# A change to a kernel

A Trainium2 kernel in raw Bass. Each change is traced through the code before it is run; then its result is given, and at the end why.

## The inputs

From the reference program:

~~~python
kernel_name = 'mk_flamingo_gated_d2_seqx_r4_74d05b'
~~~

The reference program's inputs, by name, type and shape:

~~~text
x: float32 [8, 256, 256]
ctx_512: float32 [8, 120, 128]
g_xattn: float32 [2]
g_ffn: float32 [2]
L0_xattn_Wq: float32 [256, 256]
L0_xattn_bq: float32 [256]
L0_xattn_Wk: float32 [128, 256]
L0_xattn_bk: float32 [256]
L0_xattn_Wv: float32 [128, 256]
L0_xattn_bv: float32 [256]
L0_ffn_gate_w: float32 [12, 256]
L0_ffn_expert_bias: float32 [12]
L0_ffn_w1: float32 [8, 512, 256]
L0_ffn_w2: float32 [8, 256, 512]
L1_xattn_Wq: float32 [256, 256]
L1_xattn_bq: float32 [256]
L1_xattn_Wk: float32 [128, 256]
L1_xattn_bk: float32 [256]
L1_xattn_Wv: float32 [128, 256]
L1_xattn_bv: float32 [256]
L1_xattn_Wo: float32 [256, 256]
L1_xattn_bo: float32 [256]
L1_ffn_weight: float32 [256, 256]
L1_ffn_bias: float32 [256]
~~~

## The kernel

This version passes the check below. Parts that the changes do not touch are left out, as marked.

~~~python
import itertools
from contextlib import ExitStack
import concourse.bass as bass
import numpy as np
from concourse import mybir
ALU = mybir.AluOpType
ACT = mybir.ActivationFunctionType
AX = mybir.AxisListType.X
F32, F32R, BF16, F16, I32 = (mybir.dt.float32, mybir.dt.float32r, mybir.dt.bfloat16, mybir.dt.float16,
                             mybir.dt.int32)
P = 128
B, S, D = 8, 256, 256
LK = 120
U = S // P
TILES = B * U
XP = D + 2
KP = LK + 12
VP = D + 12
C = D // P
E_ALL, E_FFN, FF = 12, 8, 512
# ... lines 21 to 26 left out
BLOCKS = 2 * TILES + E_FFN - 1
PAIRS = (BLOCKS + 1) // 2
Y_ROWS, ZEROS = 1 + 2 * TILES * P + 2 * P, 4 * CHUNK
HEADS, DK = 16, 16
NB = 4
# ... lines 32 to 57 left out
def build(nc, x, ctxT, wq0T, wk0, wv0, bq0, bk0, bv0, gateT, gbias, wmoe, wq1, wk1, wv1, wo1,
          bq1, bk1, bv1, bo1, wfT, bf, gains, c_ident, c_tri, c_count, c_token, c_head, out):
    ctx = ExitStack()
    with ctx:
        HB = B // 2 * LK
        def sb(name, shape, dt=F32, stack=ctx):
            return stack.enter_context(nc.sbuf_tensor(name, shape, dt))
        def sem(name):
            return ctx.enter_context(nc.semaphore(name))
        two = [ctx.enter_context(nc.psum_tensor(f"two{i}", [P, 1024], F32)) for i in range(4)]
        bank = [two[i // 2][:, i % 2 * 512:i % 2 * 512 + 512] for i in range(8)]
# ... lines 69 to 113 left out
        wq1_sb = sb("wq1_sb", [P, C, D])
        bo1_sb = sb("bo1_sb", [2, D])
# ... lines 116 to 127 left out
        before = sb("before", [P, E_FFN + 1, E_FFN + 1], F32, con)
# ... lines 129 to 135 left out
        lim2 = sb("lim2", [P, BLOCKS + 4], F32, con)
# ... lines 137 to 159 left out
        prob = sb("prob", [P, 2, U * LK], F32, att)
# ... lines 161 to 170 left out
        first = sb("first", [P, 2, E_FFN + 1], F32, rt)
# ... lines 172 to 182 left out
        onecol = sb("onecol", [P, TILES, BLOCKS, 2], F16, rt)
        tokcol = sb("tokcol", [P, TILES, BLOCKS, 2], F16, rt)
        cmp = sb("cmp", [P, BLOCKS + 4, 2 * E_FFN], F32, rt)
        blk = sb("blk", [P, BLOCKS + 4], F32, rt)
        blks = sb("blks", [P, 2, PAIRS], F32, rt)
        spare = sb("spare", [P, 2], F32, rt)
        second = sb("second", [P, BLOCKS], F32, rt)
        unused = sb("unused", [P, BLOCKS], F32, rt)
# ... lines 191 to 197 left out
        th = sb("th", [P, FF], F32, ex_)
        gate = sb("gate", [P, 2, FF], F32, ex_)
        gh = sb("gh", [P, 2, FF], F32R, ex_)
        gl = sb("gl", [P, 2, FF], F32R, ex_)
# ... lines 202 to 206 left out
        kpart = sb("kpart", [P, 2, C * LK])
        pad0 = sb("pad0", [P, 2 * XP - 2 * C * LK])
# ... lines 209 to 215 stand in the diff
        ql = sb("ql", [P, 2, C, S], F32R)
        xT2 = sb("xT2", [P, C, S])
# ... lines 218 to 226 left out
        xn_sb = sb("xn_sb", [P, TILES * D])
        one2 = sb("one2", [2, P], F32R)
# ... lines 229 to 237 stand in the diff
        mean3 = sb("mean3", [P, 2, U, 2])
        var3 = sb("var3", [P, 2, U])
# ... lines 240 to 246 stand in the diff
        rsum2 = sb("rsum2", [P, C, HEADS])
        att_o = sb("att_o", [P, C, U, P])
        oT = sb("oT", [P, C, S])
        amx = sb("amx", [P, B + 2])
# ... lines 251 to 260 left out
        sxn = sb("sxn", [P, P], F32R)
        zf = sb("zf", [P, 2, 2 * D], BF16)
# ... lines 263 to 270 stand in the diff
        (merge_pe, merge_act, merge_dve, kq_done, kq_ok, v0_done, v0_ok) = sems(
            "merge_pe merge_act merge_dve kq_done kq_ok v0_done v0_ok")
# ... lines 273 to 275 left out
        (xT_done, xT_copied, spread_ok, scores_done, max_done, exp_done, probT_done, probT_copied, pv_done, x1_done,
         gsum_done, gate_ok0, wvT_done, wvT_kept, wvg_done, vg_ok, var0_ok, rstd0_ok, var1_ok, rstd1_ok) = sems(
# ... lines 278 to 280 left out
        split_h, split_l = sems("split_h split_l")
        (pairs_ok, rank_done, dif_ok, ex_ok, onerow_ok, onerow_used, slots_done, slots_kept, blocks_kept, goals_kept, iota_ok, zeroed) = sems(
            "pairs_ok rank_done dif_ok ex_ok onerow_ok onerow_used slots_done slots_kept blocks_kept goals_kept iota_ok "
            "zeroed")
        (xq_ok, xgT_done, xh_ok, xl_ok, h_done, th_ok, gate_ok, g_done, gh_ok, gl_ok, y_done, y_kept) = sems(
            "xq_ok xgT_done xh_ok xl_ok h_done th_ok gate_ok g_done gh_ok gl_ok y_done y_kept")
        (x2_ok, st2_ok, var2_ok, rstd2_ok, xn2_ok, xt_done, xt_ok, q_done, q_ok, ql_ok, kp_ok, know_ok, v_ok,
         sel_ok, s_done, max_ok, nmx_ok, nt_done, nmT_ok, st_done, e_ok, pv_done2, vT_ok, w_done, o_ok, ot_done, oT_ok,
         bo_ok, bv_done, wo_done, x3_ok, var3_ok, rstd3_ok, xn3_ok, amax_ok, vT_last, xc3_last, rowmax_ok,
         y_first) = sems(
            "x2_ok st2_ok var2_ok rstd2_ok xn2_ok xt_done xt_ok q_done q_ok ql_ok kp_ok know_ok v_ok sel_ok "
            "s_done max_ok nmx_ok nt_done nmT_ok st_done e_ok pv_done2 vT_ok w_done o_ok ot_done oT_ok bo_ok bv_done wo_done "
            "x3_ok var3_ok rstd3_ok xn3_ok amax_ok vT_last xc3_last rowmax_ok "
            "y_first")
        (red_ok, red_done, scale_ok, scale2_ok, one2_ok, sxn_ok, wf8_ok, ym_ok, yf_ok, yt_ok, y8_done, y8T_ok, acc_done,
         zf_ok, of_ok) = sems(
# ... lines 297 to 331 left out
        X_LOADS = ((0, 1), (1, 4), (4, 6), (6, 8))
        def x_load(b):
            return next(k for k, (lo, hi) in enumerate(X_LOADS) if lo <= b < hi)
        def x_here(eng, b):
            lo, hi = X_LOADS[x_load(b)]
            eng.wait_ge(x_in[x_load(b)], 16 * (hi - lo))
# ... lines 338 to 372 left out
        def _(sp):
            xv = x.rearrange("(b p u) n -> p b u n", p=P, u=U)
            x4 = x_sb[:].rearrange("p (b u n) -> p b u n", b=B, u=U)[:, :, :, 0:D]
            sp.dma_start(ctxT_sb[:], ctxT).then_inc(ctx_in, 16)
            sp.dma_start(x4[:, 0], xv[:, 0]).then_inc(x_in[0], 16)
            sp.dma_start(gate_sb[:, :, 0:E_ALL], gateT).then_inc(gate_in, 16)
            sp.dma_start(gbias_sb[:], gbias.partition_broadcast(P)).then_inc(gate_in, 16)
            sp.wait_ge(wq_in, 32)
# ... lines 381 to 383 left out
            for m in range(LOADS):
# ... lines 385 to 392 left out
                if m == 0:
                    for b in range(4, B):
                        sp.dma_start(x4[:, b], xv[:, b]).then_inc(x_in[x_load(b)], 16)
                    for dst, src in late:
                        sp.dma_start(dst, src).then_inc(con_in, 16)
                    sp.dma_start(bv1_sb[:], bv1.rearrange("o (c p) -> p (o c)", p=P),
                                 allow_slow_non_contiguous=True).then_inc(con_in, 16)
            sp.dma_start(wf_sb[:], wfT).then_inc(wf_in, 16)
# ... lines 401 to 406 left out
            for dst, src in ((wq1_sb, wq1), (bq1_sb, bq1), (wo1_sb, wo1)):
                sp.dma_start(dst[:], src).then_inc(l1_in, 16)
            sp.dma_start(bo1_sb[:], bo1.partition_broadcast(2)).then_inc(l1_in, 16)
# ... lines 410 to 414 left out
            sp.wait_ge(y_done, BLOCKS)
            sp.dma_start(bf_sb[:], bf.partition_broadcast(3)).then_inc(wf_in, 16)
            for k in range(2):
                sp.wait_ge(y_stored[k], 16 * ((BLOCKS + 1 - k) // 2))
# ... lines 419 to 428 left out
        def _(pool):
            pool.dma_start(ident[:], c_ident).then_inc(id_in, 16)
            pool.dma_start(gains_sb[:], gains.partition_broadcast(P)).then_inc(cst_in, 16)
            pool.dma_start(tri[:], c_tri).then_inc(cst_in, 16)
            pool.dma_start(count[:], c_count).then_inc(cst_in, 16)
            pool.dma_start(token[:], c_token).then_inc(cst_in, 16)
            pool.dma_start(kmask[:], c_head).then_inc(cst_in, 16)
# ... lines 436 to 446 left out
            def root0(k):
                lo, hi = ROOTS0[k]
# ... lines 449 to 451 left out
                pool.tensor_tensor(std0[:, lo:hi, :], var0[:, lo:hi, :], rstd0[:, lo:hi, :], ALU.mult).then_inc(rstd0_ok, 1)
            def root1(k):
                lo, hi = ROOTS1[k]
# ... lines 455 to 460 left out
            def low(n):
                pool.wait_ge(split_h, n + 1)
                c = cols(n, CHUNK)
                pool.tensor_tensor(wl[:, c], wl[:, c].bitcast(F32), wh[:, c], ALU.subtract).then_inc(split_l, 1)
# ... lines 465 to 519 left out
            def split_keys(b):
# ... lines 521 to 523 left out
                pool.tensor_tensor(kpart[:, 1], kt1[:, cols(b, C * LK)], kpart[:, 0], ALU.subtract).then_inc(kp_ok, 1)
# ... lines 525 to 528 left out
            pool.wait_ge(goals_kept, 1)
            pool.wait_ge(zeroed, 16 * ZERO_LOADS)
            for n in range(BLOCKS):
# ... lines 532 to 540 stand in the diff
            pool.memset(vnow[:, :, :, DK + 1:2 * DK], 0.0)
            pool.memset(vnow[:, :, :, DK:DK + 1], 1.0)
            values_of(0)
# ... lines 544 to 551 left out
        def _(act):
            for dst, src in ((wk0_sb, wk0), (bk0_sb, bk0)):
                act.dma_start(dst[:], src).then_inc(wk_in, 16)
            for dst, src in ((wq0_sb, wq0T), (bq0_sb, bq0)):
                act.dma_start(dst[:], src).then_inc(wq_in, 16)
            act.dma_start(wv0_sb[:], wv0).then_inc(wv_in, 16)
            act.dma_start(bv0_sb[:], bv0.partition_broadcast(P)).then_inc(wv_in, 16)
# ... lines 559 to 561 left out
            def gains_of():
                act.wait_ge(cst_in, IN_CST)
# ... lines 564 to 579 left out
            def spread_std(b):
                if b == 0:
                    act.wait_ge(id_in, 16)
# ... lines 583 to 694 left out
            act.wait_ge(con_in, IN_CON)
# ... lines 696 to 716 left out
            def gh_of(i, k):
                wait(act, g_done, 2 * i + k + 1)
                wait(act, y_done, 2 * i + k - 1)
                nc.scalar.activation(gh[:, k, :], bank[4 + k][:], ACT.Copy).then_inc(gh_ok, 1)
            def keep_y(i, k):
                wait(act, y_done, 2 * i + k + 1)
                wait(act, y_stored[k], 16 * i)
                nc.scalar.activation(y_sb[:, k, :], bank[6 + k][:, 0:D], ACT.Copy).then_inc(y_kept, 1)
            def slot(i, k):
                if live(i, k, 4):
                    xh_of(*ahead_of(i, k, 4))
                if live(i, k, 5):
                    norm_of(*ahead_of(i, k, 5))
                if live(i, k, 3):
                    th_of(*ahead_of(i, k, 3))
                if live(i, k, 0):
                    keep_y(i, k)
                if live(i, k, 2):
                    gh_of(*ahead_of(i, k, 2))
            def pair(i):
                slot(i, 0)
                slot(i, 1)
# ... lines 739 to 755 left out
            def mask_keys(b):
                act.wait_ge(kp_ok, b + 1)
                wait(act, st_done, 2 * (b - 1))
                for k in range(2):
                    ins = nc.scalar.activation(know[:, b % 2, :, k, :], kpart[:].rearrange("p s (c k) -> p (s c) k", c=C),
                                               ACT.Copy, scale=kmask[:, k:k + 1])
                ins.then_inc(know_ok, 1)
            def copy_q(b):
                act.wait_ge(q_done, b + 1)
                wait(act, st_done, 2 * (b - 1))
                for m in range(C):
                    ins = nc.scalar.activation(qh[:, b % 2, m, :], query_bank(b)[:, m * S:(m + 1) * S], ACT.Identity,
                                               bias=bq1_sb[:, m:m + 1])
                ins.then_inc(q_ok, 1)
# ... lines 770 to 800 left out
            def scale_last():
                act.wait_ge(rstd3_ok, B)
                act.wait_ge(xc3_last, U)
                act.wait_ge(rowmax_ok, 1)
                for u in range(U):
# ... lines 806 to 829 stand in the diff
            copy_values(0, 0)
            norm2(2)
            for t in range(3, B + 2):
                if 0 <= t - 3:
                    copy_values(t - 3, 1)
                if t - 1 < B:
                    copy_xT2(t - 1)
                    mask_keys(t - 1)
# ... lines 838 to 845 left out
                if t - 1 < B:
                    copy_q(t - 1)
# ... lines 848 to 899 left out
            rescale(6)
            rescale(7)
# ... lines 902 to 907 stand in the diff
                for u in range(U):
                    ins = dve.bn_stats(stat_t[:, u, :], tile_of(b, u))
# ... lines 910 to 915 left out
            def stats0(b):
                x_here(dve, b)
                spreads(b, stat0, mean0)
                dve.tensor_reduce(var0[:, b, :], mean0[:, b, :, 1:3], AX, ALU.add).then_inc(var0_ok, 1)
            def sum_queries():
                dve.wait_ge(wq_in, 32)
# ... lines 922 to 929 left out
            def copy_biases():
                dve.wait_ge(merge_pe, BIASES)
                dve.tensor_copy(biases[:], bank[1][:, 0:C + 2]).then_inc(merge_dve, 1)
            def scale_values():
                dve.wait_ge(wv_in, 32)
# ... lines 935 to 937 left out
            def values_by_gate():
                dve.wait_ge(wvg_done, 1)
                own.mark(dve.tensor_scalar(bvg[:, D:VP], bank[4][:, E_ALL:2 * E_ALL], gain[:, 0:1], None, ALU.mult))
                dve.tensor_scalar(vg[:, D:VP], bank[4][:, 0:E_ALL], gain[:, 0:1], None, ALU.mult).then_inc(vg_ok, 1)
                own.settle()
# ... lines 943 to 945 left out
            def centre_gate():
                dve.wait_ge(gsum_done, 1)
                at = kq[:, :, 0:C * KP].rearrange("p b (c k) -> p b c k", k=KP)[:, :, :, LK:KP]
                total = bank[2][:, 0:E_ALL].unsqueeze(1).to_broadcast([P, B, E_ALL])
                for c in range(C):
                    own_gate = gate_sb[:, c, 0:E_ALL].unsqueeze(1).to_broadcast([P, B, E_ALL])
                    ins = dve.scalar_tensor_tensor(at[:, :, c, :], total, 2.0 / D, own_gate, ALU.mult, ALU.add)
                ins.then_inc(gate_ok0, 1)
            def max0_of(b):
                dve.wait_ge(scores_done, b + 1)
                wait(dve, exp_done, b - 1)
                at = bank[6 + b % 2][:, 0:U * KP].rearrange("p (u k) -> p u k", u=U)
# ... lines 958 to 964 left out
            def add_x1(b):
                dve.wait_ge(pv_done, b + 1)
                at = two[1][:].rearrange("p (u n) -> p u n", u=U)
# ... lines 968 to 972 left out
                for u in range(U):
                    ins = dve.scalar_tensor_tensor(tile_of(b, u), at[:, u, 0:D], rsum[:, u:u + 1], tile_of(b, u), ALU.mult,
# ... lines 975 to 982 left out
            def then(ins):
                own.mark(ins)
                own.settle()
            def wide(ap, n):
                return ap.unsqueeze(2).to_broadcast([P, ap.shape[1], n])
            def over(ap, n):
                return ap.unsqueeze(1).to_broadcast([P, n, ap.shape[1]])
            def logits_of(lo, hi):
                dve.wait_ge(gate_in, 32)
                dve.wait_ge(rstd1_ok, root_of(hi - 1, ROOTS1))
                t, n = slice(U * lo, U * hi), U * (hi - lo)
                then(dve.tensor_tensor(logits[:, t, :], logits[:, t, :], wide(x3[:, t, D], E_ALL), ALU.mult))
                then(dve.tensor_tensor(logits[:, t, :], logits[:, t, :], over(gbias_sb[:, 0:E_ALL], n), ALU.add))
            def highest(k, src):
                then(dve.tensor_reduce(top[:, k], src, AX, ALU.max))
            def mark_highest(k, src):
                then(dve.tensor_tensor(marked, src, wide(top[:, k], E_ALL), ALU.is_equal))
                then(dve.scalar_tensor_tensor(marked, marked, -64.0, over(count[:, 0:E_ALL], TILES), ALU.mult, ALU.add))
            def keep_first(k):
                then(dve.tensor_reduce(pick[:], marked, AX, ALU.min))
                then(dve.tensor_tensor(hot[:, k], marked, wide(pick[:], E_ALL), ALU.is_equal))
            def leave():
                then(dve.scalar_tensor_tensor(logits, hot[:, 0], -3.0e38, logits, ALU.mult, ALU.add))
            stats0(0)
# ... lines 1007 to 1018 stand in the diff
            dve.memset(before[:, E_FFN, E_FFN:E1], 1.0)
            dve.memset(part[:, 0, E_FFN:E1], -float(P))
            dve.memset(part[:, 1, E_FFN:E1], 0.0)
            dve.tensor_scalar(block0[:], count[:, 0:E_FFN], float(P), None, ALU.mult)
# ... lines 1023 to 1028 stand in the diff
            stats0(5)
            max0_of(1)
            stats0(6)
# ... lines 1032 to 1034 left out
            stats0(7)
# ... lines 1036 to 1072 left out
            dve.tensor_tensor(dif[:], top[:, 1, :], top[:, 0, :], ALU.subtract).then_inc(dif_ok, 1)
# ... lines 1074 to 1084 left out
            dve.tensor_tensor(place[:], ranks, over(block0[:], TILES), ALU.add)
            then(dve.tensor_tensor(ahead[:], part[:].unsqueeze(2).to_broadcast([P, 2, E1, E1]),
                                   before[:].unsqueeze(1).to_broadcast([P, 2, E1, E1]), ALU.mult))
            then(dve.tensor_reduce(first[:], ahead[:], AX, ALU.add))
            dve.tensor_tensor(move1[:], first[:, 0, 0:E_FFN], to_1[:], ALU.add)
            then(dve.scalar_tensor_tensor(move2[:], first[:, 1, 0:E_FFN], first[:, 0, E_FFN:E1], first[:, 0, 0:E_FFN], ALU.add,
                                          ALU.subtract))
            dve.scalar_tensor_tensor(over1[:], ranks, float(P), over(move1[:], TILES), ALU.is_ge, ALU.mult)
            then(dve.scalar_tensor_tensor(over2[:], ranks, 2.0 * P, over(move2[:], TILES), ALU.is_ge, ALU.mult))
# ... lines 1094 to 1100 left out
            then(dve.scalar_tensor_tensor(row[:].rearrange("p t k -> p (t k)"), up[:], -BLOCK_UP, pos[:], ALU.add,
                                          ALU.subtract))
# ... lines 1103 to 1105 left out
            then(dve.tensor_tensor(onecol[:], cols_are[:].unsqueeze(1).to_broadcast([P, TILES, BLOCKS, 2]),
                                   by_two(col[:], TILES, BLOCKS), ALU.is_equal))
            then(dve.tensor_tensor(tokcol[:], onecol[:], by_two(token16[:], TILES, BLOCKS), ALU.mult))
# ... lines 1109 to 1111 left out
                                  by_two(row[:, 4 * n:4 * n + 4], 4, P), ALU.is_equal).then_inc(onerow_ok, 1)
            dve.wait_ge(xn_stored, 16 * B)
            dve.tensor_scalar(spare[:], token[:, 0:2], 2.0 * TILES * P + 1.0, None, ALU.add)
# ... lines 1115 to 1125 stand in the diff
                ins = dve.scalar_tensor_tensor(blk_i[:] if k == 2 else blks[:, k, :], blk[:, n:n + BLOCKS:2],
                                               float(E_FFN ** (k + 1)), blks[:, k - 1, :] if k else blk[:, 0:BLOCKS:2],
                                               ALU.mult, ALU.add)
# ... lines 1129 to 1131 left out
            dve.tensor_scalar(second[:], bank[3][:, 0:BLOCKS], 0.0, float(TILES * P), ALU.is_lt, ALU.mult)
            for k in range(2):
                ins = dve.tensor_scalar(unused[:, k::2], bank[3][:, k:BLOCKS:2], 0.0, spare[:, k:k + 1], ALU.is_equal, ALU.mult)
# ... lines 1135 to 1139 left out
            def low(n):
                dve.wait_ge(split_h, n + 1)
                c = cols(n, CHUNK)
                own.mark(dve.tensor_tensor(wl[:, c], wl[:, c].bitcast(F32), wh[:, c], ALU.subtract))
            for n in range(POOL_LOWS, CHUNKS):
                low(n)
            def weights(part):
# ... lines 1147 to 1152 left out
                elif part == 1:
                    then(dve.tensor_scalar(cw[:], wval[:].rearrange("p k t -> p (k t)"), gain[:, 1:2], 0.5, ALU.mult, ALU.mult))
                    then(dve.tensor_tensor(wgt[:], wgt[:], wval[:], ALU.subtract))
# ... lines 1156 to 1167 left out
            def xl_of(i, k):
                wait(dve, xh_ok, 2 * i + k + 1)
                dve.tensor_tensor(xl[:, k, :], bank[k][:, 0:D], xh[:, k, :], ALU.subtract).then_inc(xl_ok, 1)
# ... lines 1171 to 1174 left out
            def gl_of(i, k):
                wait(dve, gh_ok, 2 * i + k + 1)
                dve.tensor_tensor(gl[:, k, :], bank[4 + k][:], gh[:, k, :], ALU.subtract).then_inc(gl_ok, 1)
            def slot(i, k):
                if live(i, k, 4):
                    xl_of(*ahead_of(i, k, 4))
                if live(i, k, 3):
                    gate_of(*ahead_of(i, k, 3))
                if live(i, k, 2):
                    gl_of(*ahead_of(i, k, 2))
            def pair(i):
                slot(i, 0)
                slot(i, 1)
            def quantise_wf(n):
# ... lines 1189 to 1194 left out
                dve.scalar_tensor_tensor(wf8[:], wfe[:].bitcast(F32), LEAST, wf_sb[:], ALU.max,
                                         ALU.subtract).then_inc(wf8_ok, 1)
            def pair_xz(i):
                for k in range(2):
                    slot(i, k)
# ... lines 1200 to 1203 left out
            dve.wait_ge(wf_in, 16)
            dve.tensor_reduce(red[:, 1:2], wf_sb[:], AX, ALU.max, apply_absolute_value=True).then_inc(red_ok, 1)
            gate_of(0, 0)
            slot(-1, 0)
            dve.wait_ge(red_done, 1)
            own.mark(dve.tensor_reduce(red[:, 3:4], bank[7][:, 0:P], AX, ALU.max))
            slot(-1, 1)
            for n, (i, k) in enumerate(((0, 0), (0, 1), (1, 0), (1, 1), (2, 0), (2, 1))):
                slot(i, k)
                if n < 3:
                    weights(n)
                elif n == 3:
                    scale_of_wf()
                else:
# ... lines 1218 to 1224 stand in the diff
                if b == 0:
                    dve.wait_ge(y_first, 16)
# ... lines 1227 to 1248 left out
            def low_q(b):
                dve.wait_ge(q_ok, b + 1)
                for m in range(C):
                    ins = dve.scalar_tensor_tensor(ql[:, b % 2, m, :], query_bank(b)[:, m * S:(m + 1) * S], bq1_sb[:, m:m + 1],
                                                   qh[:, b % 2, m, :], ALU.add, ALU.subtract)
                ins.then_inc(ql_ok, 1)
            def maxima(b, u, p):
                dve.wait_ge(s_done, 2 * b + u + 1)
                src = ring(ring_of_scores(b, u) + p)[:].rearrange("p (j n) -> p j n", j=2)[:, :, 0:HG * LK]
                dve.tensor_reduce(nm[:, u, 2 * HG * p:2 * HG * (p + 1)].rearrange("p (j h) -> p j h", j=2),
                                  src.rearrange("p j (h k) -> p j h k", k=LK), AX, ALU.max, negate=True).then_inc(max_ok, 1)
            def split_max(b):
                dve.wait_ge(max_ok, 4 * b + 4)
                wait(dve, nt_done, b)
                at = nmx[:].rearrange("p u (j i) -> p (u j) i", i=2 * DK)
                src = nm[:].rearrange("p u (j i) -> p (u j) i", i=HG)
                then(dve.tensor_copy(at[:, :, 0:2 * HG:2].bitcast(F32R), src))
                dve.tensor_tensor(at[:, :, 1:2 * HG:2], src, at[:, :, 0:2 * HG:2], ALU.subtract).then_inc(nmx_ok, 1)
            def divide(b, r):
                dve.wait_ge(w_done, 2 * b + r + 1)
                wait(dve, ot_done, 2 * (b - 1) + r + 1)
                at = turned(b, r).rearrange("p (h d) -> p h d", d=2 * DK)
                then(dve.reciprocal(rsum2[:, r, :], at[:, :, DK]))
                dve.tensor_tensor(att_o[:, r].rearrange("p u (h d) -> p (u h) d", d=DK), at[:, :, 0:DK],
                                  wide(rsum2[:, r, :], DK), ALU.mult).then_inc(o_ok, 1)
# ... lines 1274 to 1296 left out
            def largest_of(b):
                dve.wait_ge(xn3_ok, b + 1)
                dve.tensor_reduce(amx[:, b:b + 1], xn_sb[:, cols(b, U * D)], AX, ALU.max,
                                  apply_absolute_value=True).then_inc(amax_ok, 1)
# ... lines 1301 to 1304 left out
            def largest_of_last():
# ... lines 1306 to 1312 left out
                dve.tensor_tensor(amx[:, B - 1:B + 1], rowmax[:], rstd3[:, (B - 1) % 2, :], ALU.mult).then_inc(amax_ok, 1)
            def split_bf():
                dve.wait_ge(wf_in, 32)
# ... lines 1316 to 1344 stand in the diff
                stats2(1, u)
# ... lines 1346 to 1353 stand in the diff
            for t in range(2, B + 1):
                if t < B:
                    combine(t, 0)
# ... lines 1357 to 1369 left out
                maxima(t - 1, 0, 0)
                maxima(t - 1, 0, 1)
                divide(t - 2, 0)
                maxima(t - 1, 1, 0)
                divide(t - 2, 1)
                maxima(t - 1, 1, 1)
# ... lines 1376 to 1389 left out
            dve.wait_ge(amax_ok, B + 1)
            dve.tensor_reduce(red[:, 0:1], amx[:], AX, ALU.max, apply_absolute_value=True).then_inc(red_ok, 1)
# ... lines 1392 to 1412 left out
            dve.scalar_tensor_tensor(sxn[0:3, :], sxh[:].bitcast(F32), ident[0:3, 2:3], sxp[:], ALU.mult,
                                     ALU.subtract).then_inc(sxn_ok, 1)
# ... lines 1415 to 1440 left out
        def _(pe):
            def transpose_wk():
                pe.wait_ge(id_in, 16)
                pe.wait_ge(wk_in, 32)
# ... lines 1445 to 1447 left out
            def transpose_x0(b):
                if b == 0:
                    pe.wait_ge(id_in, 16)
                x_here(pe, b)
                wait(pe, xT_copied, b)
                for c in range(C):
                    for u in range(U):
                        k = (2 * b + u) * XP + c * P
# ... lines 1456 to 1461 stand in the diff
                              skip_group_check=True)
            def merge():
# ... lines 1464 to 1481 left out
            def keys_by_query(n):
# ... lines 1483 to 1486 left out
                elif n >= 4:
# ... lines 1488 to 1491 left out
                pe.matmul(keys_bank(n), w, ctxT_sb[:, h * HB:(h + 1) * HB], start=True, stop=True,
                          skip_group_check=True).then_inc(kq_done, 1)
            def gate_sums():
                pe.wait_ge(gate_in, 32)
# ... lines 1496 to 1500 left out
            def transpose_wv():
                pe.wait_ge(wv_in, 32)
# ... lines 1503 to 1506 left out
            def values_gate():
                pe.wait_ge(gate_ok0, 1)
                pe.wait_ge(wvT_kept, 1)
                for k in range(2):
                    for c in range(C):
                        ins = pe.matmul(bank[4][:, k * E_ALL:(k + 1) * E_ALL], wvT[:, k, c, :],
                                        kq[:, 0, c * KP + LK:(c + 1) * KP], start=c == 0, stop=c == C - 1,
                                        skip_group_check=True)
                ins.then_inc(wvg_done, 1)
            def values0(b):
# ... lines 1517 to 1524 left out
                pe.matmul(dst, ctxT_sb[:, cols(b, LK)], vg[:], start=True, stop=True,
                          skip_group_check=True).then_inc(v0_done, 1)
            def scores0(b):
# ... lines 1528 to 1532 left out
                for u in range(U):
                    dst = bank[6 + b % 2][:, u * KP:(u + 1) * KP]
                    for c in range(C):
                        pe.matmul(dst, xT[:, b, c, u, :], kq[:, b, cols(c, KP)], start=c == 0, stop=False,
                                  skip_group_check=True)
                    ins = pe.matmul(dst[:, 0:LK], spread0[:, b % 2, u, :], kq[:, b, C * KP:C * KP + LK], start=False,
                                    stop=True, skip_group_check=True)
                ins.then_inc(scores_done, 1)
            def transpose_prob(b):
                pe.wait_ge(exp_done, b + 1)
                wait(pe, probT_copied, b)
                for u in range(U):
                    ins = pe.transpose(bank[0][0:LK, u * P:(u + 1) * P], prob[:, b % 2, u * LK:(u + 1) * LK], ident[:])
# ... lines 1546 to 1556 left out
            def products1(lo, hi):
                for n, (what, m, h) in list(enumerate(P1))[lo:hi]:
                    wait(pe, p1_act, n - 3)
                    if n == 0:
                        pe.wait_ge(con_in, IN_CON)
                        pe.wait_ge(exp_done, B)
                    elif n == 1:
                        pe.wait_ge(v0_ok, B)
                    elif n == 3:
                        pe.wait_ge(probT_copied, B)
                    if what == "kt1":
                        ins = pe.matmul(p1_bank(n)[:, 0:HB], wk1_sb[:, m * P:(m + 1) * P], ctxT_sb[:, h * HB:(h + 1) * HB],
                                        start=True, stop=True)
                    else:
                        ins = pe.matmul(p1_bank(n)[0:LK, 0:D], ctxT_sb[:, m * LK:(m + 1) * LK], wv1_sb[:], start=True,
                                        stop=True)
                    ins.then_inc(p1_mm, 1)
# ... lines 1574 to 1580 stand in the diff
            merge()
            merge_biases()
            keys_by_query(0)
# ... lines 1584 to 1655 left out
            def experts(i):
                e = pe.value_load(blk_i[0:1, cols(i, 1)], min_val=0, max_val=E_FFN ** 4 - 1)
                return [e // E_FFN ** k % E_FFN * WE for k in range(4)]
# ... lines 1659 to 1666 left out
            def y_part(k, e, n):
# ... lines 1668 to 1672 left out
                if n == 3 * FC - 1:
                    ins.then_inc(y_done, 1)
# ... lines 1675 to 1699 left out
            def mix(i, k, e_y, e_h):
                y, h, x, g = live(i, k, 0), live(i, k, 3), live(i, k, 4), live(i, k, 2)
                (hi, hk), (xi, xk), (gi, gk) = ahead_of(i, k, 3), ahead_of(i, k, 4), ahead_of(i, k, 2)
                if x:
                    wait_x(xi, xk)
                    for c in range(C):
                        x_part(xk, c)
                if h:
                    wait_h(hi, hk)
                for n in range(3 * C):
                    if h:
                        h_part(hk, e_h, n)
                    if y:
                        if n == 0:
                            wait_y(i, k)
                        y_part(k, e_y, 2 * n)
                        y_part(k, e_y, 2 * n + 1)
                if g:
                    wait_g(gi, gk)
                    for c in range(FC):
                        g_part(gk, c)
            def pair(i):
                e = experts(i)
                for k in range(2):
                    mix(i, k, e[k], e[2 + k])
            mix(-2, 0, None, None)
            mix(-2, 1, None, e0[0])
            mix(-1, 0, None, e0[1])
            whole(1, 1, 7)
            mix(-1, 1, None, e1[0])
            for i in range(3):
                pair(i)
            def transpose_x(b):
                pe.wait_ge(xn2_ok, b + 1)
                wait(pe, vT_ok, 2 * (b - 1))
                for c in range(C):
                    for u in range(U):
# ... lines 1737 to 1745 stand in the diff
                wait(pe, oT_ok, min(b, B - 2))
                for u in range(U):
                    ins = pe.transpose(bank[0][:, u * P:(u + 1) * P], nmx[:, u, :], ident[:])
                ins.then_inc(nt_done, 1)
            def queries(b, m):
                pe.wait_ge(xt_ok, b + 1)
                wait(pe, o_ok, 2 * (b - 1))
                for c in range(C):
                    ins = pe.matmul(query_bank(b)[:, m * S:(m + 1) * S], wq1_sb[:, c, m * P:(m + 1) * P], xT2[:, c, :],
                                    start=(c == 0), stop=(c == C - 1))
                if m == C - 1:
                    ins.then_inc(q_done, 1)
            def scores(b, u):
# ... lines 1759 to 1763 left out
                for c in range(C):
                    for i, (q, part) in enumerate(((qh, 0), (qh, 1), (ql, 0))):
                        for j in range(NB):
                            g = slice(32 * j, 32 * j + 32)
                            at = j % 2 * 512 + c * 2 * LK
                            ins = pe.matmul(ring(n + j // 2)[:, at:at + 2 * LK], q[g, b % 2, c, u * P:(u + 1) * P],
                                            know[g, b % 2, part * C + c].rearrange("p k n -> p (k n)"),
                                            start=(i == 0), stop=(i == 2), skip_group_check=True)
                ins.then_inc(s_done, 1)
            def products_by_key(b, r, k, i, tiles):
                for j in range(2 * tiles.start, 2 * tiles.stop):
                    g = slice(32 * j, 32 * j + 32)
                    at = j % 2 * 512 + k * S
                    w, a = ((know[g, b % 2, r, k, :], qh[g, b % 2, r, :]),
                            (know[g, b % 2, C + r, k, :], qh[g, b % 2, r, :]),
                            (know[g, b % 2, r, k, :], ql[g, b % 2, r, :]),
                            (sel[g, 2 * r + k, :], nmT[g, :]))[i]
# ... lines 1781 to 1824 left out
            def transpose_o(b, r):
# ... lines 1826 to 1828 left out
                elif b == B - 1:
# ... lines 1830 to 1833 left out
            def start_projection(b):
                pe.matmul(projected(b), one2[:], bo2[:].unsqueeze(1).to_broadcast([2, U, D]), start=True, stop=False,
                          skip_group_check=True)
            def project_half(b, u, c, last):
                ins = pe.matmul(projected(b)[:, u * D:(u + 1) * D], oT[:, c, u * P:(u + 1) * P], wo1_sb[:, c, :],
                                start=False, stop=last, skip_group_check=True)
# ... lines 1840 to 1846 left out
                    start_projection(b)
                for c in range(C):
                    project_half(b, u, c, u == U - 1 and c == C - 1)
# ... lines 1850 to 1861 stand in the diff
            scores(0, 0)
            for c in range(C):
# ... lines 1864 to 1879 stand in the diff
            queries(1, 1)
            values(0, 0, 0)
            scores(1, 0)
            values(0, 0, 1)
            for t in range(2, B):
# ... lines 1885 to 1896 left out
                queries(t, 0)
                transpose_max(t - 1)
                queries(t, 1)
# ... lines 1900 to 1940 left out
            for r in range(C):
                pe.wait_ge(oT_ok, B + r)
                for u in range(U):
                    ins = pe.matmul(last_rows(u), oT[:, r, u * P:(u + 1) * P], wo1_sb[:, r, :], start=False, stop=r == C - 1,
                                    skip_group_check=True)
# ... lines 1946 to 2033 left out
~~~

## The check

Each version is built for the chip and then run in the instruction-level simulator with its race detector on. The run must end, and the outputs must be finite and agree with the reference within bounds. A version can fail by a data race, a semaphore race, a deadlock, NaN or inf, wrong values, a read of memory that it has not written, or a refusal by the build. The simulator fills memory that was never written with NaN and refuses most reads of bytes that still belong to an earlier tile. The race detector takes semaphore waits and drains, with what follows from them, as order. Queue order serves between TensorE's matmuls and transposes, except in the row-tile case below; on another engine it does not order a compute instruction's write after an earlier compute instruction's read, whatever the distance. It also counts as data races, when nothing orders them, two engines on one PSUM bank and 32-partition quadrant, reads included; two matmuls from different row tiles of one tiling mode into one bank and quadrant; and two Pool instructions in which different Q7 cores both read or both write the same 16 partitions, the cores being counted from each operand's start partition. A wait on an engine's compute instruction covers its earlier compute instructions. Most reads of SBUF or PSUM bytes last written under another tensor's name are refused, padding included.

## Change 1, to the kernel above

~~~diff
--- before.py
+++ after.py
@@ -209,7 +209,13 @@
         know = sb("know", [P, 2, 2 * C, 2, LK], F32R)
         pad1 = sb("pad1", [P, 6 * D + FF - 8 * C * LK])
         qh = sb("qh", [P, 2, C, S], F32R)
-        pad2 = sb("pad2", [P, 4 * FF + 2 * D])
+        pad2 = sb("pad2", [P, FF])
+        sel = sb("sel", [P, NB, LK], F32R)
+        pad3 = sb("pad3", [P, 2 * FF - NB * LK])
+        nmx = sb("nmx", [P, U, P])
+        own_col = sb("own_col", [P, NB, NB])
+        own_head = sb("own_head", [P, NB])
+        pad4 = sb("pad4", [P, FF - U * P - NB * NB - NB + 2 * D])
         yg0 = sb("yg0", [P, 2, U, D], F32, y0s)
         y0s.close()
         xq2 = sb("xq2", [P, 2, U, D])
@@ -229,9 +235,6 @@
         bon = sb("bon", [2, D])
         boh = sb("boh", [2, D], F32R)
         bo2 = sb("bo2", [2, D], F32R)
-        own_col = sb("own_col", [P, NB, NB])
-        own_head = sb("own_head", [P, NB])
-        sel = sb("sel", [P, NB, LK], F32R)
         vnow = sb("vnow", [LK, 3, HEADS, 2 * DK])
         yg = sb("yg", [P, 2, 2, U, D])
         stat3 = sb("stat3", [P, U, 6])
@@ -240,7 +243,6 @@
         less3 = sb("less3", [P, 2, U])
         rstd3 = sb("rstd3", [P, 2, U])
         nm = sb("nm", [P, U, HEADS])
-        nmx = sb("nmx", [P, U, P])
         nmT = sb("nmT", [P, S], F32R)
         pT = sb("pT", [LK, C, 2, 4 * S])
         vT = sb("vT", [P, C, 2 * S])
@@ -263,8 +265,8 @@
         of = sb("of", [P, 4, 2 * D])
         def sems(names):
             return [sem(name) for name in names.split()]
-        (ctx_in, gate_in, con_in, wk_in, wq_in, wv_in, id_in, cst_in, wf_in, l1_in) = sems(
-            "ctx_in gate_in con_in wk_in wq_in wv_in id_in cst_in wf_in l1_in")
+        (ctx_in, gate_in, con_in, wk_in, wq_in, wv_in, id_in, cst_in, wf_in, l1_in, warm_ok) = sems(
+            "ctx_in gate_in con_in wk_in wq_in wv_in id_in cst_in wf_in l1_in warm_ok")
         (set_up, gain_ok, act_tick, dve_tick, pool_tick, dve_own, pool_own) = sems(
             "set_up gain_ok act_tick dve_tick pool_tick dve_own pool_own")
         p1_mm, p1_act = sems("p1_mm p1_act")
@@ -532,9 +534,9 @@
                 if n + AHEAD < BLOCKS:
                     gather(n + AHEAD)
                 scatter(n)
-                if n == BLOCKS - 7:
+                if n == BLOCKS - 11:
                     root2(0)
-                elif n == BLOCKS - 3:
+                elif n == BLOCKS - 5:
                     pool.wait_ge(xq_ok, BLOCKS)
                     split_keys(0)
             pool.wait_ge(y_done, BLOCKS)
@@ -806,24 +808,28 @@
                     t = cols(2 * (B - 1) + u, D)
                     ins = nc.scalar.activation(xn_sb[:, t], xn_sb[:, t], ACT.Copy, scale=rstd3[:, (B - 1) % 2, u:u + 1])
                 ins.then_inc(xn3_ok, 1)
-            with act.Fori(1, PAIRS - 3) as i:
+            with act.Fori(1, PAIRS - 5) as i:
                 pair(i)
+            slot(PAIRS - 5, 0)
             norm2(0)
-            pair(PAIRS - 3)
+            slot(PAIRS - 5, 1)
+            pair(PAIRS - 4)
+            slot(PAIRS - 3, 0)
             copy_xT2(0)
+            slot(PAIRS - 3, 1)
             slot(PAIRS - 2, 0)
             act.wait_ge(l1_in, 16 * 4)
+            copy_q(0)
             mask_keys(0)
             slot(PAIRS - 2, 1)
-            copy_q(0)
             pair(PAIRS - 1)
+            mask_keys(1)
             nc.scalar.activation(one2[:], ones[0:2, :], ACT.Copy).then_inc(one2_ok, 1)
             copy_max(0)
             exp_of(0, 0, 0)
             exp_of(0, 0, 1)
             exp_of(0, 1, 0)
             norm2(1)
-            mask_keys(1)
             exp_of(0, 1, 1)
             copy_xT2(1)
             copy_q(1)
@@ -902,6 +908,7 @@
         @block.vector
         def _(dve):
             own = Chain(dve, dve_own, dve_tick)
+            dve.memset(prob[:], 1.0).then_inc(warm_ok, 1)
             def tile_of(b, u):
                 return x_tile(2 * b + u)
             def spreads(b, stat_t, mean_t):
@@ -1007,12 +1014,6 @@
             sum_queries()
             centre_queries()
             scale_values()
-            copy_biases()
-            centre_gate()
-            stats0(1)
-            stats0(2)
-            stats0(3)
-            values_by_gate()
             dve.wait_ge(cst_in, IN_CST)
             E1 = E_FFN + 1
             then(dve.tensor_tensor(before[:], over(count[:, 0:E1], E1), wide(count[:, 0:E1], E1), ALU.is_lt))
@@ -1023,6 +1024,12 @@
             dve.tensor_scalar(to_1[:], count[:, 0:E_FFN], -float(P), float(P * (E_FFN - 1)), ALU.mult, ALU.add)
             for k, lim in enumerate((lim1, lim2)):
                 dve.tensor_scalar(lim[:], count[:, 0:BLOCKS + 4], -float(E_FFN + k), float(P), ALU.add, ALU.mult)
+            copy_biases()
+            centre_gate()
+            stats0(1)
+            stats0(2)
+            stats0(3)
+            values_by_gate()
             max0_of(0)
             stats0(4)
             copy_v0(0)
@@ -1115,11 +1122,11 @@
             n, E2 = BLOCKS + 4, 2 * E_FFN - 1
             dve.scalar_tensor_tensor(cmp[:, :, 0:E_FFN - 1], over(first[:, 0, 1:E_FFN], n), 0.0, wide(lim1[:], E_FFN - 1),
                                      ALU.add, ALU.is_le)
-            then(dve.scalar_tensor_tensor(cmp[:, :, E_FFN - 1:E2], over(first[:, 1, 0:E_FFN], n), first[:, 0, E_FFN:E1],
-                                          wide(lim2[:], E_FFN), ALU.add, ALU.is_le))
             dve.wait_ge(slots_done, 1)
             dve.tensor_reduce(slot_i[:], bank[3][:, 0:BLOCKS].unsqueeze(2), AX, ALU.max,
                               apply_absolute_value=True).then_inc(slots_kept, 1)
+            then(dve.scalar_tensor_tensor(cmp[:, :, E_FFN - 1:E2], over(first[:, 1, 0:E_FFN], n), first[:, 0, E_FFN:E1],
+                                          wide(lim2[:], E_FFN), ALU.add, ALU.is_le))
             then(dve.tensor_reduce(blk[:], cmp[:], AX, ALU.add))
             then(dve.scalar_tensor_tensor(blk[:], cmp[:, :, E_FFN - 1], -float(E_FFN), blk[:], ALU.mult, ALU.add))
             for k, n in enumerate((1, 3, 4)):
@@ -1218,7 +1225,7 @@
                     quantise_wf(n - 4)
             with dve.Fori(3, B + 3) as i:
                 pair_xz(i)
-            with dve.Fori(B + 3, PAIRS - 6) as i:
+            with dve.Fori(B + 3, PAIRS - 8) as i:
                 pair(i)
             def combine(b, u):
                 t = x_tile(2 * b + u)
@@ -1316,29 +1323,34 @@
                 then(dve.tensor_scalar(bfp[:], bf_sb[:], red[0:3, 7:8], None, ALU.mult))
                 then(dve.tensor_copy(bfh[:], bfp[:]))
                 dve.scalar_tensor_tensor(bfn[0:3, :], bfh[:].bitcast(F32), ident[0:3, 1:2], bfp[:], ALU.mult, ALU.subtract)
-            pair(PAIRS - 6)
             for u in range(U):
-                slot(PAIRS - 5, u)
+                slot(PAIRS - 8, u)
                 combine(0, u)
-            slot(PAIRS - 4, 0)
+            slot(PAIRS - 7, 0)
             stats2(0, 0)
             stats2(0, 1)
-            slot(PAIRS - 4, 1)
+            slot(PAIRS - 7, 1)
             spread2(0)
-            for i in range(PAIRS - 3, PAIRS):
+            with dve.Fori(PAIRS - 6, PAIRS - 3) as i:
                 pair(i)
+            pair(PAIRS - 3)
+            slot(PAIRS - 2, 0)
+            dve.wait_ge(l1_in, 16 * 4)
             low_q(0)
-            dve.wait_ge(l1_in, 16 * 4)
-            dve.wait_ge(y_done, BLOCKS)
+            dve.wait_ge(y_done, BLOCKS - 1)
             dve.memset(nmx[:], 0.0)
-            dve.memset(amx[:, B + 1:B + 2], 1e-12).then_inc(amax_ok, 1)
             heads = ident[:].rearrange("p (j i k) -> p j i k", j=NB, k=2)[:, :, 0:NB, :]
             then(dve.tensor_reduce(own_col[:], heads, AX, ALU.add))
             then(dve.tensor_reduce(own_head[:], own_col[:].rearrange("p j i -> p i j"), AX, ALU.add))
             dve.tensor_copy(sel[:], wide(own_head[:], LK)).then_inc(sel_ok, 1)
-            for u in range(U):
-                for p in range(2):
-                    maxima(0, u, p)
+            dve.wait_ge(y_done, BLOCKS)
+            dve.memset(amx[:, B + 1:B + 2], 1e-12).then_inc(amax_ok, 1)
+            maxima(0, 0, 0)
+            dve.wait_ge(bv_done, 1)
+            dve.scalar_tensor_tensor(bon[:], bank[1][0:2, 0:D], -1.0, bo1_sb[:], ALU.mult, ALU.subtract)
+            maxima(0, 0, 1)
+            maxima(0, 1, 0)
+            maxima(0, 1, 1)
             split_max(0)
             for u in range(U):
                 combine(1, u)
@@ -1346,8 +1358,6 @@
             spread2(1)
             dve.tensor_scalar(sxn[:], ident[:], 0.0, None, ALU.mult)
             dve.tensor_scalar(bfn[:].rearrange("p (k n) -> p k n", k=U), over(ident[:], U), 0.0, None, ALU.mult)
-            dve.wait_ge(bv_done, 1)
-            then(dve.scalar_tensor_tensor(bon[:], bank[1][0:2, 0:D], -1.0, bo1_sb[:], ALU.mult, ALU.subtract))
             then(dve.tensor_copy(boh[:], bon[:]))
             dve.scalar_tensor_tensor(bo2[:], boh[:].bitcast(F32), ident[0:2, 1:2], bon[:], ALU.mult,
                                      ALU.subtract).then_inc(bo_ok, 1)
@@ -1456,6 +1466,12 @@
                         ins = pe.transpose(bank[5][:, c * S + u * P:c * S + u * P + P], x_sb[:, k:k + P], ident[:])
                 ins.then_inc(xT_done, 1)
             def warm(n):
+                if n == 0:
+                    pe.wait_ge(warm_ok, 1)
+                    for _ in range(4):
+                        pe.matmul(bank[7][:, 0:HB], prob[:, 0, 0:P], prob[:].rearrange("p b n -> p (b n)")[:, 0:HB], start=True,
+                                  stop=True, skip_group_check=True)
+                    return
                 pe.wait_ge(ctx_in, 16)
                 for _ in range(n):
                     pe.matmul(bank[7][:, 0:HB], ctxT_sb[:, 0:P], ctxT_sb[:, 0:HB], start=True, stop=True,
@@ -1574,7 +1590,8 @@
             def busy(dst, n):
                 for _ in range(n):
                     pe.matmul(dst, wh[:, 0:P], wh[:, 0:CHUNK], start=True, stop=True, skip_group_check=True)
-            warm(1)
+            warm(0)
+            warm(2)
             transpose_x0(0)
             transpose_wk()
             warm(1)
@@ -1737,9 +1754,9 @@
                         ins = pe.transpose(rows_bank(b)[:, c * S + u * P:c * S + u * P + P],
                                            xq2[:, b % 2, u, c * P:(c + 1) * P], ident[:])
                 ins.then_inc(xt_done, 1)
-            def unread(n, width, at=2):
+            def unread(n, width, at=2, lo=0):
                 for _ in range(n):
-                    pe.matmul(bank[at][:, 0:width], wq1_sb[:, 0, 0:P], wq1_sb[:].rearrange("p c n -> p (c n)")[:, 0:width],
+                    pe.matmul(bank[at][:, lo:lo + width], wq1_sb[:, 0, 0:P], wq1_sb[:].rearrange("p c n -> p (c n)")[:, 0:width],
                               start=True, stop=True)
             def transpose_max(b):
                 pe.wait_ge(nmx_ok, b + 1)
@@ -1850,12 +1867,14 @@
             with pe.Fori(3, PAIRS - 3) as i:
                 pair(i)
             pe.wait_ge(l1_in, 16 * 4)
-            pair(PAIRS - 3)
+            e = experts(PAIRS - 3)
+            mix(PAIRS - 3, 0, e[0], e[2])
             transpose_x(0)
+            mix(PAIRS - 3, 1, e[1], e[3])
+            queries(0, 0)
+            queries(0, 1)
             e = experts(PAIRS - 2)
             mix(PAIRS - 2, 0, e[0], None)
-            queries(0, 0)
-            queries(0, 1)
             mix(PAIRS - 2, 1, e[1], None)
             e = experts(PAIRS - 1)
             mix(PAIRS - 1, 0, e[0], None)
@@ -1864,16 +1883,22 @@
                 ins = pe.matmul(bank[1][0:2, 0:D], bv1_sb[:, c:c + 1].to_broadcast([P, 2]), wo1_sb[:, c, :], start=c == 0,
                                 stop=c == C - 1)
             ins.then_inc(bv_done, 1)
+            unread(1, C * D, 0)
             pe.wait_ge(y_kept, BLOCKS)
             scores(0, 1)
-            unread(2, C * D, 0)
+            unread(3, C * D, 0)
             pe.wait_ge(sel_ok, 1)
             scores_by_key(0, 0)
+            unread(2, D, 1, D)
             transpose_max(0)
+            unread(2, D, 1, D)
             less_maxima(0, 0)
+            unread(4, D, 1, D)
             scores_by_key(0, 1)
             less_maxima(0, 1)
+            unread(6, D, 1, D)
             transpose_x(1)
+            unread(2, D, 1, D)
             pe.wait_ge(bo_ok, 1)
             pe.wait_ge(one2_ok, 1)
             queries(1, 0)
~~~

### Trace

1. Hunks in order.
 - Allocation: `pad2` is split. `sel`, `pad3`, `nmx`, `own_col`, `own_head` and `pad4` now sit between `qh` and `yg0`, and their old places vanish.
 - `warm_ok` is new.
 - Pool: `root2(0)` moves to n = BLOCKS-11, `split_keys(0)` to n = BLOCKS-5.
 - ACT: `norm2(0)`, `copy_xT2(0)`, `copy_q(0)` and `mask_keys(1)` come earlier.
 - DVE: `prob` memset at the start; routing constants before `copy_biases`; the second `cmp` half after `slot_i`; `combine(0)` at PAIRS-8; a third Fori; `low_q(0)`, `nmx`, `sel` and `bon` earlier.
 - PE: `warm(0)` on bank 7; `transpose_x(0)` and `queries(0)` earlier; `unread` gains `lo` and writes bank 0 and the upper half of bank 1.

2. Constants. TILES = 16, so BLOCKS = 2·16+8-1 = 39 and PAIRS = 20. Block n is (n//2, n%2). The last is 38 = (19,0), and the last k = 1 block is 37 = (18,1).

3. Overlay sizes in floats. Old `pad2` is 4·512+512 = 2560. New: 512 + 480 + (1024-480 = 544) + 256 + 16 + 4 + (512-256-16-4+512 = 748) = 2560. By the sizes, `qh` (1024) lies over `gate`, `pad2` over `gh[:,0]`, `sel` over `gh[:,1]`, `pad3` over the rest of it and `gl[:,0]`, and `nmx`, `own_col` and `own_head` over `gl[:,1]`. Tensors after `bo2` move down by about 500 floats, and those after `nm` by about 750. What lies under them is not printed.

4. Is `gl[:,1]` still read when `nmx` is cleared? The line before is `dve.wait_ge(y_done, BLOCKS - 1)`, 38. That covers block 37's y matmuls, the last readers of `gh[:,1]` and `gl[:,1]`. Block 38 reads k = 0 only. `sel` follows the same wait. The memset is followed by `then(...)`, so later writes to `nmx` are settled behind it.

5. Is `qh[:,0]` free at `copy_q(0)`? It covers `gate[:,0]`. ACT has run `slot(18,0)`, whose `gh_of` for block 38 waits `g_done` 39, so the last transpose of `gate[:,0]` is complete. `l1_in` is waited before. `mask_keys(0)` follows y_done 37 from `keep_y(18,0)`, past h of block 38 in mix(17,1). `mask_keys(1)` follows `pair(19)`, whose `keep_y` waits y_done 39.

6. Slot coverage. DVE: Fori 3..B+2, then up to 11, slots of 12 and 13, Fori 14..16, pair 17, `slot(18,0)`. That last slot does gl of block 38; `slot(18,1)` and pair 19 have nothing live. ACT: 1..14, 15 split, 16, 17 split, 18, 19. PE: up to 16, then 17 as two mixes with e[2], e[3], then 18 and 19. In DVE's new Fori the furthest block is 33+4 = 37, live.

7. Does Pool stall at n = 34 on `xq_ok` 39? Norm of block 38 is in ACT slot 33, before `keep_y` of 33. If `scatter(33)` waits for that copy, the passing order needs gather 38 issued by n = 33. AHEAD is then at least 5, and the wait can end.

8. Cycle around `norm2(0)`? ACT waits after slot 30. Pool needs y 28 kept (slot 28, earlier). DVE's `spread2(0)` follows slot 27, which needs nothing past it. DVE's `combine(0, 0)` waits `y_first` after slot 24, when xl 28 and gl 26 are done, so y can reach 25. The line that raises `y_first` is left out. Batch 0 has 256 tokens, so its ranks stay below 2P, and the `move1`/`move2` placement puts them in each expert's first two blocks, 0..15. An early gather therefore has its data; its place in the program cannot be checked.

9. Cycle around `queries(0)`? `transpose_x(0)` follows mix(17,0) and needs `norm2(0)`. ACT reaches `copy_xT2(0)` after `slot(17,0)`, fed by mix(17,0). PE does mix(17,1), then queries, which wait `xt_ok`. `copy_q(0)` comes after `slot(18,0)`; `low_q(0)` waits `q_ok` after DVE's last live slot. No cycle.

10. Which bank does `transpose_x(0)` write? Block 38's transposed x sits in bank 0 after mix(17,0), and ACT and DVE may still be reading it. Bank 1 is free, since h of block 37 used its split copies. With `rows_bank(0)` = bank 1 this is ordered; with bank 0 it is a race. The definition is left out. For queries after mix(17,1), banks 0 and 1 are both free.

11. Later banks. `queries(t, 0)`, `transpose_max` (bank 0), `queries(t, 1)` are interleaved, so `query_bank` is not bank 0 for t ≥ 2. `unread(2, D, 1, D)` straight before `queries(1, 0)` fits bank 1 for queries and bank 0 for the rows of b = 1. If `rows_bank(1)` were bank 1, the `unread` after `transpose_x(1)` would destroy columns 256..511. The function's argument shows that b = 0 may differ from b = 1, but does not prove it.

12. `bon` reads bank 1 columns 0..255 while PE's `unread` writes columns 256..511, same bank and quadrant. The Trainium skill's PSUM page counts disjoint columns as a collision. Is it ordered? `bon` precedes `maxima(0, 0, 1)` on DVE. Scores take two `ring` members each; with three members outside banks 0 and 1, `scores_by_key(0, 0)` reuses members read by `maxima(0, 0, 1)` and a later one, so its reuse wait covers `bon`. That wait is in left-out lines. `bv_done` comes before `scores(0, 1)` on PE, so DVE's wait closes no cycle.

13. `bon` lost its `then`. `split_max(0)` waits `max_ok` 4, raised by DVE instructions after `bon`, before `boh` reads it. `bo1_sb` is covered by DVE's `l1_in` 64.

14. `warm(0)`: `prob` flattens to 2·240 = 480 = HB, and `prob[:, 0, 0:P]` lies within 240. The memset raises `warm_ok` and PE waits 1. ACT's first `prob` write follows `scores_done`, which PE raises after these reads. Bank 7 is written on PE before `scores0(1)` uses it.

15. Moved constants: `cst_in` comes from Pool DMAs issued first. `centre_gate` and `values_by_gate` keep their waits. The `cmp` halves are both before one `then`, whose settle covers the first half. `slot_i` touches neither.

16. `mask_keys(1)` ahead of `copy_max(0)` needs `split_keys(1)`. Even if Pool runs `root2(1)` first, DVE's path to `spread2(1)` uses scores and nt_done 0, not ACT's `copy_max`.

17. Weighing: every printed overlay and reordering closes. The riskiest new accesses are `transpose_x(0)` between the mixes, which hangs on `rows_bank(0)`, and `nmx` over `gl[:,1]`, closed by `dve.wait_ge(y_done, BLOCKS - 1)`. The first would be a data race if bank 0 were used. The printed lines establish no fault, so a pass is forecast.

Verdict before the run: it passes the check (chance of passing: 70 in 100).

### Result

The version passed the check. It also gave the right result on a Trainium2 chip.

## Why change 1 passed

A near version failed with a data race:

~~~text
PsumBankConflict: PSUM bank conflict (core 0): DVE READ(two0) and the earlier PE WRITE(two0) both use PSUM bank 1, partitions 0-31, and nothing orders them: the earlier instruction is PE instruction #1304 and engine DVE is only synchronized with PE instructions through #1259.
Prior Instruction I-4623 :  PE Matmult out=[dt.float32@two0_set+768:[[1024, 128], [1, 256]]] in=[dt.float32@wq1_sb_set:[[512, 128], [1, 256]], dt.float32@wq1_sb_set:[[512, 128], [1, 128]]] start_tensor_calc=True stop_tensor_calc=True tile_size=(128, 128) tile_position=(0, 0) 
[cut]
~~~

From that version to this one:

~~~diff
--- before.py
+++ after.py
@@ -1346,7 +1346,10 @@
             dve.wait_ge(y_done, BLOCKS)
             dve.memset(amx[:, B + 1:B + 2], 1e-12).then_inc(amax_ok, 1)
-            for u in range(U):
-                for p in range(2):
-                    maxima(0, u, p)
+            maxima(0, 0, 0)
+            dve.wait_ge(bv_done, 1)
+            dve.scalar_tensor_tensor(bon[:], bank[1][0:2, 0:D], -1.0, bo1_sb[:], ALU.mult, ALU.subtract)
+            maxima(0, 0, 1)
+            maxima(0, 1, 0)
+            maxima(0, 1, 1)
             split_max(0)
             for u in range(U):
@@ -1356,6 +1359,4 @@
             dve.tensor_scalar(sxn[:], ident[:], 0.0, None, ALU.mult)
             dve.tensor_scalar(bfn[:].rearrange("p (k n) -> p k n", k=U), over(ident[:], U), 0.0, None, ALU.mult)
-            dve.wait_ge(bv_done, 1)
-            then(dve.scalar_tensor_tensor(bon[:], bank[1][0:2, 0:D], -1.0, bo1_sb[:], ALU.mult, ALU.subtract))
             then(dve.tensor_copy(boh[:], bon[:]))
             dve.scalar_tensor_tensor(bo2[:], boh[:].bitcast(F32), ident[0:2, 1:2], bon[:], ALU.mult,
~~~

The tightest place is PSUM bank 1. DVE reads columns 0..255 of partitions 0 and 1 into `bon`, while PE's `unread(2, D, 1, D)` and its siblings write columns 256..511. The near version's message names `two0_set+768`, width 256. Since 768 - 512 = 256, this is that filler, and the only DVE read of bank 1 that the diff moves is `bon`. DVE was synchronized with PE only through #1259, and the write is #1304.

There, `bon` stood after `split_max(0)`. Its `bv_done` wait orders only the earlier bias product, and nothing made PE's fillers wait for the read. Now `bon` stands between `maxima(0, 0, 0)` and `maxima(0, 0, 1)`, before `split_max(0)`. `transpose_max(0)` waits `pe.wait_ge(nmx_ok, b + 1)`, and a wait on a DVE instruction covers its earlier ones, so every bank 1 filler after it is ordered. The first pair, straight after `scores_by_key(0, 0)`, must be ordered by that function's waits, likely on `max_ok`, which are left out; the pass shows that an order exists.

The deciding rule is in the Trainium skill's PSUM page and in the message: two engines on one bank and quadrant must be ordered, disjoint columns included. The skill reports such collisions measured on the chip. The near version on a chip: not run.

The trace in hindsight. The forecast was right. Step 12 decided it: it found the `bon` read against the fillers and traced the order through DVE's position before `maxima(0, 0, 1)`. It rested on a guess about three `ring` members and on left-out waits, and missed that the printed `nmx_ok` wait covers all bank 1 fillers but the first pair. Step 17 is false in "every printed overlay and reordering closes": step 10 left `rows_bank(0)` open. It also ranked `transpose_x(0)` and `nmx` above the bank 1 pair. Steps 7, 8, 10, 11 and 16 rested partly on left-out lines; the pass settles that none of these doubts is a fault in the simulator. The sum of 2560 floats holds.

To carry over. When filler matmuls are pointed at the unused columns of a PSUM bank, find every other engine's read or write of that bank and quadrant and check that before the first filler PE waits on something that covers it, such as a later compute instruction of that engine, or that it waits for the fillers.
